# A change to a kernel

A Trainium2 kernel in raw Bass. Each change is traced through the code before it is run; then its result is given, and at the end why.

## The inputs

From the reference program:

~~~python
kernel_name = 'mk_gps_d1_gnn_r8_dc9ed9'
~~~

The reference program's inputs, by name, type and shape:

~~~text
x: float32 [6250, 256]
src: int32 [100000]
dst: int32 [100000]
L0_gnn_W: float32 [256, 256]
L0_gnn_b: float32 [256]
L0_mix_wq: float32 [256, 256]
L0_mix_bq: float32 [256]
L0_mix_wk: float32 [256, 256]
L0_mix_bk: float32 [256]
L0_mix_wv: float32 [256, 256]
L0_mix_bv: float32 [256]
L0_mix_wo: float32 [256, 256]
L0_mix_bo: float32 [256]
L0_ffn_gate_w: float32 [256, 8]
L0_ffn_gate_b: float32 [8]
L0_ffn_w1: float32 [8, 256, 1024]
L0_ffn_b1: float32 [8, 1024]
L0_ffn_w2: float32 [8, 1024, 256]
L0_ffn_b2: float32 [8, 256]
~~~

## The kernel

This version passes the check below. Parts that the changes do not touch are left out, as marked.

~~~python
from contextlib import ExitStack
import concourse.bass as bass
from concourse import mybir
F32 = mybir.dt.float32
F16 = mybir.dt.float16
I32 = mybir.dt.int32
ALU = mybir.AluOpType
ACT = mybir.ActivationFunctionType
AX = mybir.AxisListType.X
P = 128
D = 256
DK = D // P
DX = D + 1
DC = D - 1
# ... lines 15 to 18 left out
NT = -(-N // P)
LAST = N - (NT - 1) * P
E = 100000
EC = -(-E // P)
G = 4
# ... lines 24 to 30 left out
EQ = -(-EC // (G * BODY)) * BODY
TURNS = EQ // BODY
ECP = EQ * G
PACK = 256
# ... lines 35 to 40 left out
NX = 8
F = 1024
FC = F // P
# ... lines 44 to 48 left out
LO = 2048.0
ROW = D + 4
C_RSTD, C_NMR, C_PRB, C_TOK = D, D + 1, D + 2, D + 3
RB = 6
# ... lines 53 to 58 left out
T0 = 8
LEAD = 3
END = NT + BEHIND
# ... lines 62 to 67 stand in the diff
BIG = 1.0e6
EPS = 1e-5
PAD_DST = 100000.0
MAGIC = 1.5 * 2.0 ** 23
def gps_block(nc, x, src, dst, gnn_w, gnn_b, wq, bq, wk, bk, wv, bv, wo, bo,
              gate_w, gate_b, w1, b1, w2, b2, out):
    table = nc.dram_tensor("table", [NT * P, 2 * D], F16).ap()
    rows = nc.dram_tensor("rows", [ROWS, ROW], F32).ap()
    rows_t = rows.rearrange("(s p) d -> s p d", p=P)
    x_t = x[0:(NT - 1) * P, :].rearrange("(t p) d -> t p d", p=P)
    out_t = out[0:(NT - 1) * P, :].rearrange("(t p) d -> t p d", p=P)
    w1_v = w1.rearrange("e (k p) f -> (e k) p f", p=P)
    with ExitStack() as ctx:
        def sb(name, shape, dt=F32):
            return ctx.enter_context(nc.sbuf_tensor(name, shape, dt))
# ... lines 83 to 104 left out
        new_row = upper_of(64)[0:1, :]
        base_row = upper_of(64)[0:1, :]
# ... lines 107 to 112 stand in the diff
        dif = shared[:, 0:NB * D].rearrange("p (b d) -> p b d", d=D)
        xall = shared[:, x0:x0 + NT * DX].rearrange("p (t d) -> p t d", d=DX)
        at = [RING * D]
        def part_of(n):
            at[0] += n
            assert at[0] <= x0 + NT * DX, at[0] - x0 - NT * DX
            return shared[:, at[0] - n:at[0]]
        ms = part_of(DK * GW).rearrange("p (k n) -> p k n", k=DK)
        bob = part_of(D)
        w1b = part_of(DK * F).rearrange("p (h k f) -> p h k f", h=2, k=DK)
        jrow = part_of(JB * ROW).rearrange("p (a d) -> p a d", a=JB)
        xj = part_of(D)
# ... lines 125 to 136 stand in the diff
        gt = shared[:, set0 + 600:set0 + 600 + DK * D].rearrange("p (k n) -> p k n", k=DK)
        ksr = shared[:, set0 + 1200:set0 + 1200 + D]
# ... lines 139 to 145 left out
        wgs = sb("wgs", [P, DK, GW])
        ks = sb("ks", [P, DK, P])
# ... lines 148 to 150 left out
        xgs = sb("xgs", [P, NT, NX])
        std = sb("std", [P, NT])
# ... lines 153 to 165 stand in the diff
        chunk_id = sb("chunk_id", [P, EBLK])
        chunk_i = sb("chunk_i", [P, EBLK], I32)
# ... lines 168 to 180 left out
        mv = sel_f[:, 0:2 * NT].rearrange("p (t a) -> p t a", a=2)
        rstd = sel_f[:, 2 * NT:3 * NT]
# ... lines 183 to 188 stand in the diff
        row_at = sb("row_at", [P, RB], I32)
        jtok = sb("jtok", [P, FB], I32)
        lg = sb("lg", [P, 5, NX])
# ... lines 192 to 200 left out
        pA = bank("pA")
        pD = bank("pD")
        pT = bank("pT")
        pQ = bank("pQ")
        pH0 = bank("pH0")
        pH1 = bank("pH1")
        pY = bank("pY")
        pX = bank("pX")
# ... lines 209 to 218 stand in the diff
        x_in = [sem(f"x_in{i}") for i in range(BATCHES)]
        block = ctx.enter_context(nc.Block())
        class Chain:
# ... lines 222 to 227 left out
            def mark(self, ins):
                ins.then_inc(self.s, 1)
                self.n += 1
            def wait(self):
                self.eng.wait_ge(self.s, self.at + self.n)
        def hold(eng, name):
            eng.sem_inc(S[name], 1)
# ... lines 235 to 252 left out
        def _(sp):
# ... lines 254 to 275 left out
            sp.dma_start(wks[:, :, D:GW], gate_w.rearrange("(k p) n -> p k n", p=P)).then_inc(S["w_late"], 16)
# ... lines 277 to 291 left out
                sp.dma_start(rows_t[i * ES + 1:i * ES + 1 + JOBS, :, :].rearrange("s p d -> p s d"),
                             empty.rearrange("p (a d) -> p a d", a=1).broadcast_to([P, JOBS, ROW])).then_inc(S["zeroed"], 16)
# ... lines 294 to 306 stand in the diff
                if last:
                    sp.dma_start(out[(NT - 1) * P:N, :], rows_sb[0:LAST, t % RB, 0:D]).then_inc(S["row_st"], 16)
                else:
                    sp.dma_start(out_t[bass.ds(t, 1), :, :].rearrange("t p d -> p (t d)"),
                                 rows_sb[:, bass.ds(t % RB, 1), 0:D].rearrange("p a d -> p (a d)")).then_inc(S["row_st"], 16)
            def stored(t):
                sp.wait_ge(S["row_st"], t * 16 + 16)
                sp.sem_inc(S["row_stored"], 1)
            def load_rows(j, scattered, first=False):
# ... lines 316 to 325 left out
                sp.dma_start(jrow[:, bass.ds(j % JB, 1), :].rearrange("p a d -> p (a d)"),
                             rows_t[bass.ds(tile, 1), :, :].rearrange("t p d -> p (t d)")).then_inc(S["j_in"], 16)
            def load_weights(j, first=False):
                e = load_plan(sp, j, 1)
                for h, (used, name) in enumerate((("h0_ps", "w1a_in"), ("h1_ps", "w1b_in"))):
# ... lines 331 to 333 left out
                    sp.dma_start(w1b[:, h, :, :], w1_v[bass.ds(e * DK, DK), :, h * 512:h * 512 + 512].rearrange("k p f -> p k f")).then_inc(S[name], 16)
            def load_bias(j, first=False):
# ... lines 336 to 339 left out
                sp.dma_start(b2r, b2[bass.ds(e, 1), :].broadcast_to([P, D])).then_inc(S["b2_in"], 16)
            def load_out(e):
                sp.dma_start(w2s[:, bass.ds(e * FC * D, FC * D)].rearrange("p (c d) -> p c d", c=FC),
                             w2[bass.ds(e, 1), :, :].rearrange("e (c p) d -> p (e c) d", p=P)).then_inc(S["w_big"], 16)
            def step(t, rows=True, weights=True, bias=True, big=False):
                if not isinstance(t, int) or 1 <= t <= NT:
# ... lines 346 to 368 stand in the diff
            sp.wait_ge(S["tail_ok"], 1)
            n = sp.value_load(tail_n, min_val=LEAD, max_val=NX * JOBS)
            with sp.Fori(0, n - 2) as i:
# ... lines 372 to 378 left out
            sp.wait_ge(S["fin_sc"], end * 16 + 32)
# ... lines 380 to 382 left out
        def _(g):
            g.memset(edges[:, 0:ESTG].bitcast(I32), int(PAD_DST)).then_inc(S["e_padded"], 1)
            g.memset(edges[:, ESTG:2 * ESTG].bitcast(I32), 0).then_inc(S["e_padded"], 1)
            g.memset(xall[:, NT - 1, 0:D], 0.0).then_inc(S["x_pad"], 1)
            g.iota(iota_i, [[1, P]], base=0, channel_multiplier=0).then_inc(S["iota_ok"], 1)
            g.iota(chunk_i[:, :], [[P, EBLK]], base=0, channel_multiplier=1).then_inc(S["iota_ok"], 1)
# ... lines 389 to 425 left out
                g.sem_inc(S["fin_free"], 1)
# ... lines 427 to 459 left out
                g.sem_inc(S["relayed"], 1)
# ... lines 461 to 506 left out
        def _(a):
# ... lines 508 to 531 left out
            for t in range(NT + 2):
# ... lines 533 to 540 left out
                if t == 3 * NB:
                    for w, b in enumerate((pH0, pH1)):
                        a.wait_ge(S["gw_wide"], w + 1)
                        a.activation(turned_w[:, w, :, :].rearrange("p k n -> p (k n)"), b[:, :], ACT.Copy).then_inc(S["gw_sb"], 1)
            def features(t, b):
                a.wait_ge(S["kb_ok"], t + 1)
                a.activation(kr[:, b, :], kb[:, b, :], ACT.Relu)
                a.activation(kb[:, b, :], kb[:, b, :], ACT.Exp).then_inc(S["ke_ok"], 1)
# ... lines 549 to 558 left out
            a.activation(gt[:, :, :].rearrange("p k n -> p (k n)"), pY[:, :], ACT.Copy)
            a.activation(ksr[0:1, :], pX[0:1, 0:D], ACT.Copy).then_inc(S["gt_ok"], 1)
            a.wait_ge(S["m_ps"], 1)
# ... lines 562 to 584 stand in the diff
            def softmax(t):
                a.wait_ge(S["nmx_ok"], t + 1)
                a.activation(rows_sb[:, t % RB, C_TOK:C_TOK + 1].bitcast(I32), tok_i[:, bass.ds(t, 1)], ACT.Copy)
                a.activation(lg[:, 1, :], lg[:, 0, :], ACT.Exp, bias=sc[:, 4:5], scale=-1.0, accum_out=sc[:, 5:6]).then_inc(S["ex_ok"], 1)
            def job_rows(j):
                a.wait_ge(S["j_in"], j * 16 + 16)
                a.sem_inc(S["act_hold"], 1)
                a.activation(xj, jrow[:, j % JB, 0:D], ACT.Identity,
                             scale=jrow[:, j % JB, C_RSTD:C_RSTD + 1],
                             bias=jrow[:, j % JB, C_NMR:C_NMR + 1]).then_inc(S["xj_ok"], 1)
            def job_bias(j):
                a.wait_ge(S["b2_in"], j * 16 + 16)
                a.sem_inc(S["act_hold"], 1)
                a.activation(b2r, b2r, ACT.Copy, scale=jrow[:, j % JB, C_PRB:C_PRB + 1]).then_inc(S["b2_ok"], 1)
            def columns(t, node, job):
                a.wait_ge(S["t_ps"], t + 1)
                lo, hi = 0 if node else D, 2 * D if job else D
                a.activation(cols[:, lo:hi], pT[:, lo:hi], ACT.Copy).then_inc(S["t_sb"], 1)
            def hidden(j):
                e = load_plan(a, j, 1)
                for h, (name, ph) in enumerate((("h0_ps", pH0), ("h1_ps", pH1))):
                    a.wait_ge(S[name], j + 1)
                    for c in range(FC // 2):
                        ins = a.activation(hs[:, h * FC // 2 + c, :], ph[:, c * P:(c + 1) * P], ACT.Relu,
                                           bias=b1s[:, bass.ds(e * FC + h * FC // 2 + c, 1)])
                    ins.then_inc(S["h_sb"], 1)
            def step(t, turn=True, work=True, out_=True):
# ... lines 612 to 621 stand in the diff
                    deviation(t - 1)
                if out_:
                    job_bias(t - T0 - 1)
                if work:
                    hidden(t - T0)
# ... lines 627 to 639 stand in the diff
            a.wait_ge(S["tail_ok"], 1)
            n = a.value_load(tail_n, min_val=LEAD, max_val=NX * JOBS)
            with a.Fori(0, n - 1) as i:
# ... lines 643 to 651 left out
        def _(pe):
# ... lines 653 to 723 left out
            pe.sem_inc(S["slots"], FIRST)
            pe.sem_inc(S["oh_slots"], OQ - 1)
            with pe.register("held") as at_r, pe.register("pair") as pair_r, pe.register("now") as now_r, pe.register("last") as last_r:
# ... lines 727 to 733 left out
                    pe.sem_inc(S["pe_hold"], 1)
# ... lines 735 to 743 left out
                def sum_start(w):
                    lo = pe.snap(w // PACK)
# ... lines 746 to 748 left out
                    with pe.If(at_ < lo):
                        with pe.Fori(at_, lo) as f:
                            pe.wait_ge(S["relayed"], f + 1)
                            pe.sem_inc(S["slots"], 1)
                        pe.sem_inc(S["pe_hold"], 1)
                    pe.matmul(pA[:, :], zero16, any16, start=True, stop=False)
                def sum_some():
                    now, last = pe.snap(now_r), pe.snap(last_r)
                    with pe.If(now < last):
                        add(now, False)
                        pe.reg_add(now_r, now_r, 1)
                        pe.sem_inc(S["pe_hold"], 1)
                def sum_rest():
                    now, last = pe.snap(now_r), pe.snap(last_r)
                    with pe.If(now < last):
                        with pe.Fori(now, last) as f:
                            add(f, False)
# ... lines 766 to 793 stand in the diff
                    if isinstance(t, int) and t == NT - 1:
                        pe.wait_ge(S["px_free"], NT)
                    for c, m in ((GW, tri16), (GW + NX, ones16)):
                        pe.matmul(pX[:, c:c + NX], m, oh16[:, :], start=True, stop=False)
                        ins = pe.matmul(pX[:, c:c + NX], ones16, cnt16[:, :], start=False, stop=True)
                    return ins
                def expert(j):
                    e = load_plan(pe, j, 1)
                    if not isinstance(j, int) or j >= 1:
                        pe.wait_ge(S["y_sb"], j)
                        pe.sem_inc(S["pe_hold"], 1)
                    for c in range(FC):
                        if c % (FC // 2) == 0:
                            pe.wait_ge(S["h_sb"], j * 2 + (1 if c == 0 else 2))
                            pe.sem_inc(S["pe_hold"], 1)
                        ins = pe.matmul(pY[:, 0:D], hs[:, c, :], w2s[:, bass.ds(e * FC * D + c * D, D)], start=(c == 0), stop=(c == FC - 1))
                    ins.then_inc(S["y_ps"], 1)
                def hidden(j):
                    for h in range(2):
                        pe.wait_ge(S["w1b_in" if h else "w1a_in"], j * 16 + 16)
                        for c in range(FC // 2):
                            for k in range(DK):
                                ins = pe.matmul((pH0, pH1)[h][:, c * P:(c + 1) * P], w1b[:, h, k, c * P:(c + 1) * P],
# ... lines 817 to 826 stand in the diff
                    pe.sem_inc(S["pe_hold"], 1)
                    for k in range(DK):
                        ins = pe.transpose(pT[:, D + k * P:D + (k + 1) * P], xj[:, k * P:(k + 1) * P], ident[:, :])
                    return ins
                def step(t, turn=True, work=True, out_=True):
                    inner = not isinstance(t, int)
                    if inner or 1 <= t <= NT:
                        ins = project_sum(t - 1)
                    else:
                        pe.wait_ge(S["t_sb"], t)
                    if inner or 2 <= t:
# ... lines 838 to 849 stand in the diff
                        hidden(t - T0)
                    if inner or t < NT:
                        ins = turn_sums(t)
                    if turn:
                        ins = turn_rows(t - T0 + 1)
# ... lines 855 to 860 stand in the diff
                    project(t)
                for t in range(NT):
                    if t + KB - 1 < NT:
                        project(t + KB - 1)
                    rows_n, last = (LAST, True) if t == NT - 1 else (P, False)
                    sum_keys(t, t % KB, rows_n, last)
                    if t == RING_X:
                        pe.wait_ge(S["kv_used"], t + KB + 1)
                        pe.sem_inc(S["slots"], RQ - FIRST)
# ... lines 870 to 887 left out
                ins.then_inc(S["kvt_ps"], 1)
                sum_some()
                pe.wait_ge(S["kvt_ok"], 1)
                for k in range(DK):
                    ins = pe.matmul((pQ, pT)[k][:, 0:GW], kvt[:, k, :], wos[:, k, :], start=True, stop=True)
# ... lines 893 to 910 stand in the diff
                pe.wait_ge(S["tail_ok"], 1)
                n = pe.value_load(tail_n, min_val=LEAD, max_val=NX * JOBS)
                with pe.Fori(0, n - 1) as i:
                    j = i + J0
                    expert(j - 1)
                    pe.wait_ge(S["t_sb"], i + END)
                    pe.sem_inc(S["pe_hold"], 1)
                    hidden(j)
                    turn_rows(j + 1).then_inc(S["t_ps"], 1)
                end = pe.value_load(last_job, min_val=J0, max_val=J0 + NX * JOBS)
                expert(n + (J0 - 2))
                pe.wait_ge(S["t_sb"], end + (END - J0))
                pe.sem_inc(S["pe_hold"], 1)
# ... lines 924 to 926 left out
        def _(v):
# ... lines 928 to 946 left out
            def edge_columns(a):
# ... lines 948 to 951 left out
                v.tensor_copy(t[:, 512:ECP], b1_[:, 0:ECP - 512]).then_inc(S["e_copied"], 1)
# ... lines 953 to 956 left out
            def rest(t):
# ... lines 958 to 960 left out
                v.tensor_tensor(dif[:, t % NB, 0:DC], xall[:, t, 0:DC], tall[:, t, 0:DC], ALU.subtract).then_inc(S["ln_dif"], 1)
# ... lines 962 to 967 stand in the diff
                v.sem_inc(S["gc_in"], 1)
            def last_row():
                v.wait_ge(S["w_in"], 16 * 7)
                c.mark(v.tensor_tensor(wgs[:, 0, 0:D], wgs[:, 0, 0:D], w_last, ALU.subtract))
# ... lines 972 to 1070 left out
            def keys(t, b):
                v.wait_ge(S["k_ps"], t + 1)
                c.mark(v.scalar_tensor_tensor(xgs[:, t, :], keys_ps(t)[:, D:GW], std[:, t:t + 1], xgs[:, t, :], ALU.mult, ALU.add))
                v.tensor_tensor(kb[:, b, :], keys_ps(t)[:, 0:D], bks, ALU.add).then_inc(S["kb_ok"], 1)
# ... lines 1075 to 1081 stand in the diff
                v.reg_mov(pair_r, 1)
                def one_hot(ch, wait=True):
                    n = v.snap(pair_r)
                    if wait:
                        v.wait_ge(S["oh_slots"], n)
                    v.tensor_tensor(onehot[:, n % OQ, :, :],
                                    tile_iota[:, :].rearrange("p (a n) -> p a n", a=1).broadcast_to([P, G, P]),
                                    dst_t[:, bass.ds(ch % EQ * G, G)].rearrange("p (g a) -> p g a", a=1).broadcast_to([P, G, P]),
                                    ALU.is_equal).then_inc(S["oh_ready"], 1)
                    v.reg_add(pair_r, pair_r, 1)
                def one_hots(lo, hi, wait=True):
# ... lines 1093 to 1098 left out
                def some():
                    mid, end = v.snap(mid_r), v.snap(end_r)
                    with v.If(mid < end):
                        one_hot(mid)
                        v.reg_add(mid_r, mid_r, 1)
                        v.sem_inc(S["dve_hold"], 1)
                def late():
                    mid, end = v.snap(mid_r), v.snap(end_r)
                    with v.If(mid < end):
                        one_hots(mid, end)
# ... lines 1109 to 1153 stand in the diff
                    v.wait_ge(S["row_free"], t + 1)
# ... lines 1155 to 1162 stand in the diff
                    assert k.n == K["x1_c"]
                    hold(v, "dve_hold")
                    v.bn_aggr(sc[:, 0:2], stats[:, 0, 0, :]).then_inc(S["st_ok"], 1)
                def route(t):
                    k = part("route_c", t)
                    v.wait_ge(S["sd_ok"], t + 1)
# ... lines 1169 to 1174 left out
                    v.tensor_reduce(sc[:, 4:5], lg[:, 0, :], AX, ALU.min).then_inc(S["nmx_ok"], 1)
                    v.wait_ge(S["nmx_ok"], t + 1)
# ... lines 1177 to 1179 left out
                    v.tensor_scalar(oh16[:, :], expert_m8[:, :], sc[:, 6:7], None, ALU.is_equal).then_inc(S["oh_ok"], 1)
                    assert k.n == K["route_c"]
                def place(t):
# ... lines 1183 to 1188 left out
                    v.wait_ge(S["px_ps"], t + 2)
# ... lines 1190 to 1196 left out
                    v.scalar_tensor_tensor(row_at[:, bass.ds(t % RB, 1)], sc[:, 8:9], float(NX * ES * P + P - 1), sc[:, 9:10],
                                           ALU.add, ALU.add).then_inc(S["row_ok"], 1)
                def plan(j, least=float(P)):
# ... lines 1200 to 1204 left out
                    k.mark(v.scalar_tensor_tensor(next_tile_[0:1, :], next_tile_[0:1, :], pout[0:1, 0:1], next_tile_[0:1, :], ALU.is_equal, ALU.add))
                    assert k.n == K["plan_c"], k.n
# ... lines 1207 to 1213 stand in the diff
                    v.sem_inc(S["dve_hold"], 1)
# ... lines 1215 to 1228 stand in the diff
                    v.sem_inc(S["j_free"], 1)
                def step(t, planned=True, job=True):
# ... lines 1231 to 1259 stand in the diff
                v.wait_ge(S["tab_st"], 16 * BATCHES)
                for t in range(NT + 2):
# ... lines 1262 to 1276 left out
                v.wait_ge(S["kvt_ps"], 1)
# ... lines 1278 to 1282 left out
                v.sem_inc(S["kvt_ok"], 1)
                some()
                v.wait_ge(S["ms_ok"], 2)
                v.wait_ge(S["zeroed"], 16 * (NX - 1))
                v.wait_ge(S["scat_done"], 16)
                v.wait_ge(S["bo_in"], 16)
                c(v.tensor_scalar(gbs[:, :], gbs[:, :], -1.0, None, ALU.mult))
                v.sem_inc(S["row_stored"], RB)
                v.sem_inc(S["row_free"], RB - 1)
                v.sem_inc(S["fin_free"], FB - 1)
# ... lines 1293 to 1305 stand in the diff
                c.wait()
                v.wait_ge(S["plan_c"], PLANNED * K["plan_c"])
                c(v.scalar_tensor_tensor(lg[0:1, 0, :], pX[0:1, GW + NX:GW + 2 * NX], float(CAP), first_row[0:1, :], ALU.min, ALU.add))
# ... lines 1309 to 1345 left out
~~~

## The check

Each version is built for the chip and then run in the instruction-level simulator with its race detector on. The run must end, and the outputs must be finite and agree with the reference within bounds. A version can fail by a data race, a semaphore race, a deadlock, NaN or inf, wrong values, a read of memory that it has not written, or a refusal by the build. The simulator fills memory that was never written with NaN and refuses most reads of bytes that still belong to an earlier tile.

## Change 1, to the kernel above

~~~diff
--- before.py
+++ after.py
@@ -62,6 +62,10 @@
 J0 = END - T0
 PLANNED = J0 + LEAD
 JB = 4
+TICKS_OF = (8, 7, 5, 5, 4, 4, 4, 3, 2, 2, 2, 2, 2)
+TICK0 = [sum(TICKS_OF[:t]) for t in range(len(TICKS_OF) + 1)]
+ATT = len(TICKS_OF)
+assert TICK0[-1] == NT + 1 and ATT > T0 + 1
 FB = 4
 PB = 8
 GW = D + NX
@@ -107,6 +111,7 @@
         bvs = upper_of(D)
         thr = upper_of(64)[:, 0:NT]
         xts = sb("xts", [P, NT, DK, P])
+        base = xts[:, :, :, :].rearrange("p t k n -> p t (k n)")
         shared = sb("shared", [P, FIRST * G * D + NT * DX])
         x0 = FIRST * G * D
         gathered = shared[:, 0:RING * D].bitcast(F16).rearrange("p (s d) -> p s d", d=2 * D)
@@ -125,12 +130,12 @@
         cols = part_of(2 * D)
         st, xjt = cols[:, 0:D], cols[:, D:2 * D]
         hs = part_of(F).rearrange("p (c n) -> p c n", c=FC)
-        y = part_of(3 * D).rearrange("p (a d) -> p a d", a=3)
+        y = part_of(2 * D).rearrange("p (a d) -> p a d", a=2)
         fin = part_of(FB * D).rearrange("p (a d) -> p a d", a=FB)
         b2r = part_of(D)
         qr, qe, qf, qn = part_of(D), part_of(D), part_of(D), part_of(D)
-        ss = part_of(D)
-        tb = part_of(D)
+        ss = part_of(2 * D)
+        dn = part_of(D)
         xres = part_of(D)
         set0 = RING * D + DK * GW + D
         gs = shared[:, set0:set0 + DK * DX].rearrange("p (k n) -> p k n", k=DK)
@@ -153,13 +158,14 @@
         bqs = sb("bqs", [P, DK])
         gbs = sb("gbs", [P, NX])
         ident = sb("ident", [P, P])
+        ident_lo = sb("ident_lo", [P, P])
         tri = sb("tri", [P, P])
         c16 = sb("c16", [P, 4, P], F16)
         zero16, ones16, tri16 = c16[:, 0, :], c16[:, 1, :], c16[:, 2, :]
         any16 = c16[:, :, :].rearrange("p a b -> p (a b)")
         expert_m8 = sb("expert_m8", [P, NX])
         eps = sb("eps", [P, 2])
-        src_t = sb("src_t", [P, ECP], I32)
+        src_t = sb("src_t", [P, ECP], mybir.dt.uint16)
         dst_t = sb("dst_t", [P, ECP])
         cmin = sb("cmin", [P, EBLK])
         cmax = sb("cmax", [P, EBLK])
@@ -183,6 +189,7 @@
         iota_i = tile_iota[:, :].bitcast(I32)
         stats = sb("stats", [P, 2, NB, 6])
         deg = sb("deg", [P, 2])
+        finite = sb("finite", [P, D], I32)
         rdeg = sb("rdeg", [P, 2])
         rows_sb = sb("rows_sb", [P, RB, ROW])
         empty = rows_sb[:, 0, :]
@@ -209,10 +216,10 @@
         names = """w_in wg_ok w_late w_more w_big consts iota_ok ident_ok e_src e_dst e_padded e_f32 e_ps e_copied e_bound e_bt e_lohi
           e_rowps e_row e_newps e_new e_baseps spans_ok idx_ok x_pad zeroed tab_st rows_z ln_stats ln_std ln_rs ln_xn ln_xv
           xt_ps xt_sb ln_hi ln_dif ln_lo gw_wide gw_sb gc_in gc_ps gc_ok k_ps kb_ok ke_ok kk_ok kv_used gs_ok gt_ps gt_ok
-          kvt_ps kvt_ok m_ps ms_ok bo_in slots relayed oh_slots oh_ready agg_done rdeg_ok ah_ok s_ok xr_in tb_ok
-          qd_ps qe_ok qf_ok dn_ok qn_ok px_ps px_free t_ps t_sb x1_ok st_ok sd_ok nmx_ok ex_ok oh_ok row_ok row_st
+          kvt_ps kvt_ok m_ps ms_ok bo_in slots relayed oh_slots oh_ready agg_done rdeg_ok ah_ok xr_in xo_ok
+          d_ps q_ps o_ps qe_ok qf_ok dn_ok qn_ok px_ps px_free t_ps t_sb x1_ok st_ok sd_ok nmx_ok ex_ok oh_ok row_ok row_st
           row_stored row_free scat_done plan_ok tail_ok w1a_in w1b_in b2_in j_in j_free xj_ok h0_ps h1_ps h_sb y_ps y_sb
-          fin_ok fin_sc fin_free dve_c tile_c agg_c share_c x1_c route_c place_c plan_c post_c b2_ok sp_hold act_hold dve_hold
+          fin_ok fin_sc fin_free dve_c tile_c agg_c share_c out_c x1_c route_c place_c plan_c post_c b2_ok sp_hold act_hold dve_hold
           pool_hold pe_hold""".split()
         S = {n: sem(n) for n in names}
         landed = [sem(f"landed{j}") for j in range(RQ)]
@@ -294,13 +301,20 @@
             sp.wait_ge(S["ms_ok"], 2)
             sp.dma_start(bob, bo.partition_broadcast(P)).then_inc(S["bo_in"], 16)
             sp.dma_start(xres, x_t[0, :, :]).then_inc(S["xr_in"], 16)
-            def load_res(t, last=False):
-                sp.wait_ge(S["tb_ok"], t)
+            def load_res(i, last=False):
+                sp.wait_ge(S["xo_ok"], i)
                 hold(sp, "sp_hold")
                 if last:
                     sp.dma_start(xres[0:LAST, :], x[(NT - 1) * P:N, :]).then_inc(S["xr_in"], 16)
                 else:
-                    sp.dma_start(xres, x_t[bass.ds(t, 1), :, :].rearrange("t p d -> p (t d)")).then_inc(S["xr_in"], 16)
+                    sp.dma_start(xres, x_t[bass.ds(i, 1), :, :].rearrange("t p d -> p (t d)")).then_inc(S["xr_in"], 16)
+            def load_res_of(t):
+                lo, hi = max(TICK0[t], 1), min(TICK0[t + 1], NT - 1)
+                if lo < hi:
+                    with sp.Fori(lo, hi) as i:
+                        load_res(i)
+                if TICK0[t] <= NT - 1 < TICK0[t + 1]:
+                    load_res(NT - 1, True)
             def store_x1(t, last=False):
                 sp.wait_ge(S["x1_ok"], t + 1)
                 hold(sp, "sp_hold")
@@ -346,23 +360,24 @@
                     store_x1(t - 1, isinstance(t, int) and t == NT)
                 if rows:
                     load_rows(t - T0 + 2, t * 16 - 16, rows == "first")
-                if not isinstance(t, int) or t + 1 < NT:
-                    load_res(t + 1, isinstance(t, int) and t + 1 == NT - 1)
                 if weights:
                     load_weights(t - T0 + 1, weights == "first")
                 if bias:
                     load_bias(t - T0, bias == "first")
                 if big:
                     load_out(t)
+                if isinstance(t, int) and t < ATT:
+                    load_res_of(t)
                 if not isinstance(t, int) or 1 <= t <= NT:
                     stored(t - 1)
-            step(0, False, False, False, True)
-            with sp.Fori(1, T0 - 2) as t:
+            for t in range(T0 - 2):
                 step(t, False, False, False, True)
             step(T0 - 2, "first", False, False, True)
             step(T0 - 1, True, "first", False, True)
             step(T0, True, True, "first")
-            with sp.Fori(T0 + 1, NT - 2) as t:
+            for t in range(T0 + 1, ATT):
+                step(t)
+            with sp.Fori(ATT, NT - 2) as t:
                 step(t)
             for t in range(NT - 2, END):
                 step(t)
@@ -562,23 +577,32 @@
             for k in range(DK):
                 a.activation(ms[:, k, :], (pQ, pT)[k][:, 0:GW], ACT.Copy).then_inc(S["ms_ok"], 1)
             def ready(t):
-                a.wait_ge(S["rdeg_ok"], t + 1)
+                a.wait_ge(S["agg_done"], t + 1)
                 a.sem_inc(S["act_hold"], 1)
-                a.activation(ss, pA[:, 0:D], ACT.Copy, scale=rdeg[:, 0:1]).then_inc(S["ah_ok"], 1)
-            def query(t, den=True):
-                if isinstance(t, int) and t == 0:
-                    a.wait_ge(S["qd_ps"], 1)
-                else:
-                    a.wait_ge(S["qf_ok"], t)
+                if not isinstance(t, int) or t > 0:
+                    a.wait_ge(S["rdeg_ok"], t)
                     a.sem_inc(S["act_hold"], 1)
-                    a.wait_ge(S["qd_ps"], t + 1)
+                a.activation(ss, pA[:, :], ACT.Copy).then_inc(S["ah_ok"], 1)
+            def query(i):
+                a.wait_ge(S["q_ps"], i + 1)
+                a.sem_inc(S["act_hold"], 1)
                 for out_, f in ((qr, ACT.Relu), (qe, ACT.Exp)):
                     for k in range(DK):
                         ins = a.activation(out_[:, k * P:(k + 1) * P], pQ[:, k * P:(k + 1) * P], f, bias=bqs[:, k:k + 1])
                 ins.then_inc(S["qe_ok"], 1)
-            def divisor(t):
-                a.wait_ge(S["qd_ps"], t + 2)
-                a.activation(qn, pQ[:, D:2 * D], ACT.Identity, bias=eps[:, 1:2]).then_inc(S["dn_ok"], 1)
+            def tick(i):
+                a.wait_ge(S["d_ps"], i + 1)
+                a.sem_inc(S["act_hold"], 1)
+                a.activation(dn, pT[:, 0:D], ACT.Identity, bias=eps[:, 1:2]).then_inc(S["dn_ok"], 1)
+                if not isinstance(i, int) or i + 1 < NT:
+                    query(i + 1)
+            def ticks_of(t):
+                lo, hi = TICK0[t], min(TICK0[t + 1], NT - 1)
+                if lo < hi:
+                    with a.Fori(lo, hi) as i:
+                        tick(i)
+                if lo <= NT - 1 < TICK0[t + 1]:
+                    tick(NT - 1)
             def deviation(t):
                 a.wait_ge(S["st_ok"], t + 1)
                 a.activation(sd[:, 0:1], sc[:, 1:2], ACT.Sqrt, bias=eps[:, 0:1]).then_inc(S["sd_ok"], 1)
@@ -612,10 +636,6 @@
                 inner = not isinstance(t, int)
                 if inner or t < NT:
                     ready(t)
-                if inner or t + 1 < NT:
-                    query(t + 1)
-                if inner or t < NT:
-                    divisor(t)
                 if turn:
                     job_rows(t - T0 + 1)
                 if inner or 1 <= t <= NT:
@@ -627,13 +647,16 @@
                 columns(t, inner or t < NT, turn)
                 if inner or 1 <= t <= NT:
                     softmax(t - 1)
+                if not inner and t < ATT:
+                    ticks_of(t)
             query(0)
-            step(0, False, False, False)
-            with a.Fori(1, T0 - 1) as t:
+            for t in range(T0 - 1):
                 step(t, False, False, False)
             step(T0 - 1, True, False, False)
             step(T0, True, True, False)
-            with a.Fori(T0 + 1, NT - 1) as t:
+            for t in range(T0 + 1, ATT):
+                step(t)
+            with a.Fori(ATT, NT - 1) as t:
                 step(t)
             for t in range(NT - 1, END):
                 step(t)
@@ -766,28 +789,54 @@
                         pe.sem_inc(S["pe_hold"], 1)
                     add(last, True)
                     pe.reg_mov(at_r, last)
-                def query(t):
+                def query(i):
                     for m in range(DK):
                         for k in range(DK):
                             ins = pe.matmul(pQ[:, m * P:(m + 1) * P], wqs[:, k, m * P:(m + 1) * P],
-                                            xts[:, bass.ds(t, 1), k, :].rearrange("p t n -> p (t n)"),
+                                            xts[:, bass.ds(i, 1), k, :].rearrange("p t n -> p (t n)"),
                                             start=(k == 0), stop=(k == DK - 1))
-                    return ins
-                def divisor(t):
+                    ins.then_inc(S["q_ps"], 1)
+                def divisor():
                     for m in range(DK):
-                        ins = pe.matmul(pQ[:, D + m * P:D + (m + 1) * P], ks[:, m, :], qf[:, m * P:(m + 1) * P], start=True, stop=True)
-                    return ins
+                        ins = pe.matmul(pT[:, m * P:(m + 1) * P], ks[:, m, :], qf[:, m * P:(m + 1) * P], start=True, stop=True)
+                    ins.then_inc(S["d_ps"], 1)
+                def attend():
+                    for m in range(DK):
+                        pe.matmul(pD[:, 0:GW], qn[:, m * P:(m + 1) * P], ms[:, m, :], start=(m == 0), stop=False)
+                    pe.matmul(pD[:, 0:D], tri[0:1, :], bob[0:1, :], start=False, stop=True).then_inc(S["o_ps"], 1)
+                def tick(i):
+                    inner = not isinstance(i, int)
+                    if inner or i < NT:
+                        pe.wait_ge(S["qf_ok"], i + 1)
+                        pe.sem_inc(S["pe_hold"], 1)
+                        divisor()
+                    if inner or i + 1 < NT:
+                        query(i + 1)
+                    if inner or i >= 2:
+                        pe.wait_ge(S["xo_ok"], i - 1)
+                        pe.sem_inc(S["pe_hold"], 1)
+                    if not inner and i == NT:
+                        pe.wait_ge(S["qn_ok"], NT)
+                    if inner or i >= 1:
+                        attend()
+                    sum_some()
+                def ticks_of(t):
+                    pe.wait_ge(S["t_sb"], t + 1)
+                    for i in range(TICK0[t], min(TICK0[t + 1], 2)):
+                        tick(i)
+                    lo, hi = max(TICK0[t], 2), min(TICK0[t + 1], NT - 1)
+                    if lo < hi:
+                        with pe.Fori(lo, hi) as i:
+                            tick(i)
+                    for i in range(max(TICK0[t], NT - 1), TICK0[t + 1]):
+                        tick(i)
                 def project_sum(t):
                     pe.wait_ge(S["t_sb"], t + 1)
                     pe.sem_inc(S["pe_hold"], 1)
-                    pe.wait_ge(S["qn_ok"], t + 1)
                     if not isinstance(t, int) or t >= 1:
-                        pe.sem_inc(S["pe_hold"], 1)
                         pe.wait_ge(S["px_free"], t)
-                    pe.matmul(pX[:, 0:GW], st[:, 0:P], wgs[:, 0, :], start=True, stop=False)
-                    pe.matmul(pX[:, 0:GW], st[:, P:D], wgs[:, 1, :], start=False, stop=False)
-                    for m in range(DK):
-                        ins = pe.matmul(pX[:, 0:GW], qn[:, m * P:(m + 1) * P], ms[:, m, :], start=False, stop=(m == DK - 1))
+                    for k in range(DK):
+                        ins = pe.matmul(pX[:, 0:GW], st[:, k * P:(k + 1) * P], wgs[:, k, :], start=(k == 0), stop=(k == DK - 1))
                     return ins
                 def count(t):
                     pe.wait_ge(S["oh_ok"], t + 1)
@@ -817,10 +866,13 @@
                                                 xjt[:, k * P:(k + 1) * P], start=(k == 0), stop=(k == DK - 1))
                         ins.then_inc(S["h1_ps" if h else "h0_ps"], 1)
                 def turn_sums(t):
-                    pe.wait_ge(S["s_ok"], t + 1)
+                    pe.wait_ge(S["ah_ok"], t + 1)
                     pe.sem_inc(S["pe_hold"], 1)
+                    if isinstance(t, int) and 1 <= t <= ATT:
+                        pe.wait_ge(S["dn_ok"], min(TICK0[t], NT))
                     for k in range(DK):
-                        ins = pe.transpose(pT[:, k * P:(k + 1) * P], ss[:, k * P:(k + 1) * P], ident[:, :])
+                        pe.matmul(pT[:, k * P:(k + 1) * P], ss[:, k * P:(k + 1) * P], ident[:, :], start=True, stop=False)
+                        ins = pe.matmul(pT[:, k * P:(k + 1) * P], ss[:, D + k * P:D + (k + 1) * P], ident_lo[:, :], start=False, stop=True)
                     return ins
                 def turn_rows(j):
                     pe.wait_ge(S["xj_ok"], j + 1)
@@ -838,12 +890,6 @@
                         ins = count(t - 2)
                     if inner or t >= 1:
                         ins.then_inc(S["px_ps"], 1)
-                    if inner or t < NT:
-                        pe.wait_ge(S["qf_ok"], t + 1)
-                        pe.sem_inc(S["pe_hold"], 1)
-                        if inner or t + 1 < NT:
-                            query(t + 1)
-                        divisor(t).then_inc(S["qd_ps"], 1)
                     if out_:
                         expert(t - T0 - 1)
                     if work:
@@ -855,6 +901,8 @@
                     ins.then_inc(S["t_ps"], 1)
                     if inner or t + 1 < NT:
                         sum_start(load_span(t + 1))
+                        if not inner and t < ATT:
+                            ticks_of(t)
                         sum_rest()
                 sum_start(load_span(0))
                 for t in range(KB - 1):
@@ -893,18 +941,17 @@
                 ins.then_inc(S["m_ps"], 1)
                 sum_some()
                 pe.wait_ge(S["ms_ok"], 2)
-                query(0).then_inc(S["qd_ps"], 1)
+                query(0)
                 sum_some()
                 sum_rest()
-                step(0, False, False, False)
-                step(1, False, False, False)
-                with pe.Fori(2, T0 - 1) as t:
+                for t in range(T0 - 1):
                     step(t, False, False, False)
                 step(T0 - 1, True, False, False)
                 step(T0, True, True, False)
                 pe.wait_ge(S["w_big"], 16 * NX)
-                step(T0 + 1)
-                with pe.Fori(T0 + 2, NT - 1) as t:
+                for t in range(T0 + 1, ATT):
+                    step(t)
+                with pe.Fori(ATT, NT - 1) as t:
                     step(t)
                 for t in range(NT - 1, END):
                     step(t)
@@ -962,6 +1009,7 @@
             def gate_columns():
                 c.mark(v.memset(new_row[:, :], 0.0))
                 c.mark(v.memset(wide_b[:, 0, :, :], 1.0))
+                c.mark(v.tensor_scalar(ident_lo[:, :], ident[:, :], 1.0 / LO, None, ALU.mult))
                 for k in range(DK):
                     c.mark(v.tensor_copy(wide_b[:, 1, k, :], gbias[:, k:k + 1].broadcast_to([P, P])))
                 c.wait()
@@ -1075,7 +1123,7 @@
             def features(t, b):
                 v.wait_ge(S["ke_ok"], t + 1)
                 v.scalar_tensor_tensor(kr[:, b, :], kb[:, b, :], 1.0, kr[:, b, :], ALU.min, ALU.add).then_inc(S["kk_ok"], 1)
-            K = {"agg_c": 2, "share_c": 1, "x1_c": 2, "route_c": 6, "place_c": 6, "tile_c": 1, "plan_c": 5, "post_c": 4}
+            K = {"agg_c": 2, "share_c": 1, "out_c": 1, "x1_c": 2, "route_c": 6, "place_c": 6, "tile_c": 1, "plan_c": 5, "post_c": 4}
             def part(name, t):
                 return Chain(v, S[name], t * K[name])
             with v.register("pair_v") as pair_r, v.register("first") as first_r, v.register("early_end") as mid_r, v.register("end") as end_r:
@@ -1109,45 +1157,73 @@
                         v.sem_inc(S["dve_hold"], 1)
                 def next_tile(t):
                     load_ends(t + 1)
+                    v.wait_ge(S["agg_done"], t + 1)
+                    v.sem_inc(S["dve_hold"], 1)
                     v.wait_ge(S["oh_ready"], v.snap(pair_r))
                     v.sem_inc(S["dve_hold"], 1)
                     p = part("tile_c", t)
                     p(v.tensor_scalar(tile_iota[:, :], tile_iota[:, :], float(P), None, ALU.add))
                     early()
-                def queries(t):
-                    if not isinstance(t, int) or t > 0:
-                        v.wait_ge(S["qn_ok"], t)
+                def queries(i):
+                    if not isinstance(i, int) or i >= 1:
+                        v.wait_ge(S["qn_ok"], i)
                         hold(v, "dve_hold")
-                    v.wait_ge(S["qe_ok"], t + 1)
+                    v.wait_ge(S["qe_ok"], i + 1)
                     v.scalar_tensor_tensor(qf, qe, 1.0, qr, ALU.min, ALU.add).then_inc(S["qf_ok"], 1)
-                def shares(t):
-                    k = part("share_c", t)
-                    v.wait_ge(S["qf_ok"], t + 1)
-                    hold(v, "dve_hold")
-                    v.wait_ge(S["dn_ok"], t + 1)
-                    hold(v, "dve_hold")
-                    k(v.reciprocal(qn, qn))
+                def shares(i):
+                    k = part("share_c", i)
+                    v.wait_ge(S["qf_ok"], i + 1)
+                    hold(v, "dve_hold")
+                    v.wait_ge(S["dn_ok"], i + 1)
+                    hold(v, "dve_hold")
+                    k(v.reciprocal(dn, dn))
                     assert k.n == K["share_c"]
-                    v.tensor_tensor(qn, qf, qn, ALU.mult).then_inc(S["qn_ok"], 1)
+                    if not isinstance(i, int) or i >= 1:
+                        hold(v, "dve_hold")
+                        v.wait_ge(S["o_ps"], i)
+                        hold(v, "dve_hold")
+                    v.tensor_tensor(qn, qf, dn, ALU.mult).then_inc(S["qn_ok"], 1)
+                def result(i):
+                    k = part("out_c", i)
+                    v.wait_ge(S["o_ps"], i + 1)
+                    hold(v, "dve_hold")
+                    v.wait_ge(S["xr_in"], i * 16 + 16)
+                    hold(v, "dve_hold")
+                    k.mark(v.tensor_tensor(xgs[:, i, :], pD[:, D:GW], xgs[:, i, :], ALU.add))
+                    assert k.n == K["out_c"]
+                    v.tensor_tensor(base[:, i, :], pD[:, 0:D], xres, ALU.add).then_inc(S["xo_ok"], 1)
+                def tick(i):
+                    inner = not isinstance(i, int)
+                    if inner or i < NT:
+                        shares(i)
+                    if inner or i + 1 < NT:
+                        queries(i + 1)
+                    if inner or i >= 1:
+                        result(i - 1)
+                def ticks_of(t):
+                    for i in range(TICK0[t], max(TICK0[t], 1) + (t > 0)):
+                        tick(i)
+                    lo, hi = max(TICK0[t], 1) + (t > 0), min(TICK0[t + 1], NT - 1)
+                    if lo < hi:
+                        with v.Fori(lo, hi) as i:
+                            tick(i)
+                            some()
+                    for i in range(max(lo, NT - 1), TICK0[t + 1]):
+                        tick(i)
+                        some()
                 def degrees(t):
                     k = part("agg_c", t)
-                    v.wait_ge(S["agg_done"], t + 1)
-                    hold(v, "dve_hold")
-                    k.mark(v.tensor_scalar(deg[:, 0:1], pA[:, DC:D], 1.0, None, ALU.max))
-                    k(v.tensor_scalar(deg[:, 1:2], pA[:, DC:D], 1.0, LO, ALU.max, ALU.mult))
+                    v.wait_ge(S["ah_ok"], t + 1)
+                    hold(v, "dve_hold")
+                    k.mark(v.tensor_scalar(deg[:, 0:1], ss[:, DC:D], 1.0, None, ALU.max))
+                    k(v.tensor_scalar(deg[:, 1:2], ss[:, DC:D], 1.0, -1.0, ALU.max, ALU.mult))
                     assert k.n == K["agg_c"]
                     v.reciprocal(rdeg[:, :], deg[:, :]).then_inc(S["rdeg_ok"], 1)
-                def combine(t):
-                    v.wait_ge(S["ah_ok"], t + 1)
-                    hold(v, "dve_hold")
-                    v.scalar_tensor_tensor(ss, pA[:, D:2 * D], rdeg[:, 1:2], ss, ALU.mult, ALU.add).then_inc(S["s_ok"], 1)
-                def residual(t):
-                    v.wait_ge(S["xr_in"], t * 16 + 16)
-                    hold(v, "dve_hold")
-                    v.tensor_tensor(tb, bob, xres, ALU.add).then_inc(S["tb_ok"], 1)
                 def node_out(t):
                     k = part("x1_c", t)
-                    v.wait_ge(S["tb_ok"], t + 1)
+                    v.wait_ge(S["rdeg_ok"], t + 1)
+                    hold(v, "dve_hold")
+                    v.wait_ge(S["xo_ok"], t + 1)
                     hold(v, "dve_hold")
                     v.wait_ge(S["row_stored"], t + 1)
                     hold(v, "dve_hold")
@@ -1155,8 +1231,8 @@
                     hold(v, "dve_hold")
                     v.wait_ge(S["px_ps"], t + 1)
                     hold(v, "dve_hold")
-                    v.tensor_tensor(rows_sb[:, t % RB, 0:D], pX[:, 0:D], tb, ALU.add).then_inc(S["x1_ok"], 1)
-                    k.mark(v.scalar_tensor_tensor(lg[:, 4, :], pX[:, D:GW], -1.0, xgs[:, t, :], ALU.mult, ALU.subtract))
+                    v.scalar_tensor_tensor(rows_sb[:, t % RB, 0:D], pX[:, 0:D], rdeg[:, 0:1], base[:, t, :], ALU.mult, ALU.add).then_inc(S["x1_ok"], 1)
+                    k.mark(v.scalar_tensor_tensor(lg[:, 4, :], pX[:, D:GW], rdeg[:, 1:2], xgs[:, t, :], ALU.mult, ALU.subtract))
                     v.wait_ge(S["x1_ok"], t + 1)
                     hold(v, "dve_hold")
                     k(v.bn_stats(stats[:, 0, 0, :], rows_sb[:, t % RB, 0:D]))
@@ -1207,7 +1283,7 @@
                     v.tensor_copy(planw[0:1, bass.ds(j % PB, 1)], pout[0:1, 0:1]).then_inc(S["plan_ok"], 1)
                 def post(j):
                     k = part("post_c", j)
-                    y1, mask, yc = y[:, 0, :], y[:, 1, :].bitcast(I32), y[:, 2, :]
+                    y1, mask, yc = y[:, 0, :], finite[:, :], y[:, 1, :]
                     v.wait_ge(S["y_ps"], j + 1)
                     v.sem_inc(S["dve_hold"], 1)
                     v.wait_ge(S["b2_ok"], j + 1)
@@ -1215,14 +1291,14 @@
                     v.scalar_tensor_tensor(y1, pY[:, 0:D], jrow[:, j % JB, C_PRB:C_PRB + 1], b2r, ALU.mult, ALU.add).then_inc(S["y_sb"], 1)
                     v.wait_ge(S["y_sb"], j + 1)
                     v.sem_inc(S["dve_hold"], 1)
+                    v.wait_ge(S["fin_free"], j + 1)
+                    v.sem_inc(S["dve_hold"], 1)
                     k.mark(v.tensor_scalar(mask, y1, 0.0, 0.0, ALU.mult, ALU.is_equal))
                     k(v.tensor_scalar(yc, y1, -1.0e4, 1.0e4, ALU.max, ALU.min))
                     k(v.scalar_tensor_tensor(yc, y1, 0.0, yc, ALU.min, ALU.max))
                     hold(v, "dve_hold")
                     k(v.copy_predicated(yc, mask, y1))
                     assert k.n == K["post_c"], k.n
-                    v.wait_ge(S["fin_free"], j + 1)
-                    v.sem_inc(S["dve_hold"], 1)
                     v.tensor_copy(jtok[:, bass.ds(j % FB, 1)], jrow[:, j % JB, C_TOK:C_TOK + 1].bitcast(I32))
                     v.tensor_tensor(fin[:, j % FB, :], yc, jrow[:, j % JB, 0:D], ALU.add).then_inc(S["fin_ok"], 1)
                     v.wait_ge(S["fin_ok"], j + 1)
@@ -1231,29 +1307,24 @@
                     inner = not isinstance(t, int)
                     if inner or t < NT:
                         late()
-                        degrees(t)
                     if inner or t + 1 < NT:
                         next_tile(t)
-                    if inner or t < NT:
-                        combine(t)
                     if inner or 1 <= t <= NT:
                         node_out(t - 1)
+                    if inner or t < NT:
+                        degrees(t)
                     if inner or t >= 2:
                         place(t - 2)
                     if planned:
                         plan(t - T0 + LEAD, 1.0 if isinstance(t, int) and t == END - 1 else float(P))
                     if inner or t >= 1:
                         v.sem_inc(S["px_free"], 1)
-                    if inner or t < NT:
-                        shares(t)
-                    if inner or t + 1 < NT:
-                        queries(t + 1)
-                    if inner or t < NT:
-                        residual(t)
                     if inner or 1 <= t <= NT:
                         route(t - 1)
                     if job:
                         post(t - T0 - 1)
+                    if not inner and t < ATT:
+                        ticks_of(t)
                 v.sem_inc(S["oh_ready"], 1)
                 load_ends(0)
                 early()
@@ -1293,13 +1364,13 @@
                 v.sem_inc(S["j_free"], JB)
                 queries(0)
                 some()
-                step(0, False, False)
-                step(1, False, False)
-                with v.Fori(2, T0 - LEAD) as t:
+                for t in range(T0 - LEAD):
                     step(t, False, False)
-                with v.Fori(T0 - LEAD, T0 + 1) as t:
+                for t in range(T0 - LEAD, T0 + 1):
                     step(t, True, False)
-                with v.Fori(T0 + 1, NT - 1) as t:
+                for t in range(T0 + 1, ATT):
+                    step(t)
+                with v.Fori(ATT, NT - 1) as t:
                     step(t)
                 for t in range(NT - 1, END):
                     step(t)
~~~

### Trace

1. Hunks in order.
- Constants `TICKS_OF`, `TICK0`, `ATT` = 13, with one assert of two conditions.
- `base`, a view of `xts`; `y` loses D, `ss` gains D, `tb` becomes `dn`.
- New `ident_lo`, `finite`; `src_t` becomes uint16.
- Semaphores: `s_ok`, `tb_ok`, `qd_ps` go; `xo_ok`, `d_ps`, `q_ps`, `o_ps`, `out_c` arrive.
- SP: `load_res` moves to per-tick loops; step loops partly unrolled.
- ACT: `ready` copies all of pA; `query`, `tick`, `ticks_of`.
- PE: `query`, `divisor` (into pT), `attend` (into pD), `tick`; `project_sum` drops attention; `turn_sums` becomes four matmuls.
- DVE: `ident_lo`, `next_tile` wait, `shares`, `result`, `tick`, `degrees`, `node_out`, `post`, step order, unrolled loops.

2. Constants. The sums are 8, 15, 20, 25, 29, 33, 37, 40, 42, 44, 46, 48, 50. The assert needs NT = 49, so N is at most 6272. That fits uint16 and agrees with 50 = NT + 1. ATT = 13 > 9 holds.

3. Space. Inside `shared`: y −256, ss +256, tb to dn 0, so the `part_of` assert is unchanged. Separate tensors: `finite` +1024 B, `ident_lo` +512 B, together 1536 B. `src_t` saves 2·ECP, and ECP is at least EC = 782, so at least 1564 B. The total does not grow.

4. `src_t` as uint16. Its writer `v.tensor_copy(t[:, 512:ECP], ...)` can cast, and the values fit. The lines that use it as gather indices are left out, so whether they accept this dtype cannot be read here.

5. PE ticks, t=0: i = 0, 1 unrolled, then Fori 2..7. t=1: 8..14. t=11: 46, 47. t=12: lo = hi = 48, then `range(48, 50)` gives 48 and 49. ACT: t=0 gives 0..7, t=12 gives only 48. DVE: t=0 gives 0, then Fori 1..7; t=11 gives 46, then Fori 47; t=12 gives 48, then 49. The engines agree; tick 49 holds only attention 48 and result 48.

6. Does `attend()` in tick i read qn of item i−1 after it is written? PE waits for qf_ok ≥ i+1. That increment comes from DVE `queries(i)`, which first waits `v.wait_ge(S["qn_ok"], i)`. The needed value is implied. At i = 49 there is no query, and `pe.wait_ge(S["qn_ok"], NT)` stands in.

7. Is qn overwritten too soon? `shares(i)` waits o_ps ≥ i, counting attends 0..i−1. PE tick i makes the i-th attend without needing `shares(i)`: its waits are qf_ok i+1 and xo_ok i−1, both from DVE tick i−1. No cycle at i=2: xo_ok 1 comes from `result(0)` in DVE tick 1, which needs o_ps 1 from PE tick 1.

8. PSUM banks. pQ: query(i+1) follows qf_ok i+1, which follows qe_ok i+1, after ACT read it. pT: divisor(i) follows qf_ok i+1, hence qn_ok i, hence dn_ok i. The first divisor of a step follows t_sb t+1. `turn_sums(t)` waits dn_ok TICK0[t]: 8 at t=1, min(50, 49) = 49 at t=13. pD: attend for i−1 waits xo_ok i−1, after `result(i-2)` read the bank. pA: `sum_start` for t+1 follows the ah_ok t+1 wait in `turn_sums`, and DVE no longer reads pA.

9. Accumulation flags. In `turn_sums` each column half opens with start=True and closes before the next opens, so clearing the bank's bits harms no open group. The Trainium skill's PSUM page says start clears bits and not data; half 0 survives. In `attend` the m=0 matmul starts 264 columns, m=1 adds, and the bias matmul adds on 0:D. Columns D:GW are in no matmul with stop=True, which that page gives no observable effect on hardware.

10. Is row 0 of `tri` all ones, so bob reaches every token? Its construction is left out. `place` adds `NX * ES * P + P - 1`, while each expert's region begins one tile in (`i * ES + 1`). A first token lands at offset P only if its rank is 1, an inclusive prefix, so tri[0, m] = 1 for all m. This is inferred but consistent. bob has landed: DVE waits bo_in before `queries(0)`, and PE waits qf_ok before any attend.

11. SBUF reuse. qf is rewritten by queries(i+1) after dn_ok i+1 (PE has read it) and qn_ok i+1. qr and qe are rewritten after q_ps i+2, behind qf_ok i+1. dn is rewritten after d_ps i+2, behind qf_ok i+2 and so qn_ok i+1. ss at `ready(t)` waits rdeg_ok t for DVE's read, and agg_done t+1, raised by PE work after `turn_sums(t-1)`. `base[:, i]` overwrites xts tile i only after o_ps i+1, long after query(i) was drained through qe_ok.

12. xres. SP step 0 loads 1..7, each after xo_ok i. DVE ticks 0..7 give results 0..6, so xo_ok 7 permits load 7. Step 1 loads 8..14; result(7) uses load 7. Step 12 has an empty loop, then `load_res(NT - 1, True)` after xo_ok 48. Only one DMA is in flight on xr_in. `stored(t-1)` now sits behind these loads, but rows are preloaded by RB = 6, so DVE step t does not need it.

13. `node_out(t-1)` needs xo_ok t. After step 0 it is 7, after step 11 it is 47, after step 12 it is 49. rdeg comes from `degrees(t-1)`; `degrees(t)` now follows `node_out(t-1)`, whose reads have been waited for through x1_ok and its chain. The xgs write in `result` is only marked, but the following DVE op raises xo_ok; the ScalarE/VectorE queues are strict FIFO per the skill's PSUM page. That page does not literally state completion order, while the in-order accumulation of marks leaves this a small doubt.

14. Values. Old: ss normalised, then projected. New: raw sum plus lo/LO, projected, multiplied by 1/max(deg, 1): the same linear map. ident_lo = 1/2048 = 1/LO. Gate: rdeg[:, 1] = −1/deg, so pX·(−1/deg) − (xgs + pD gate) equals the old negated sum. The bias enters 0:D only, as before.

15. `ident_lo` reads `ident` in `gate_columns`; whether DVE has waited for ident there is left out. PE's use follows `c.wait()` and gc_in.

16. One-hots. For t ≥ 1, DVE's first tick has no `some()`, while PE runs `sum_some()` after every tick. PE's j-th such call needs at most the j-th one-hot of its tile, and the first E come from `early()`. With E ≥ 1 the one-hot is likely there in time, since the PE work that DVE tick i waits for (divisor, query and attend) is issued before `sum_some`. `early` is left out; its role is to prefill. The added `agg_done` wait in `next_tile` comes after `late()` has supplied the tile's one-hots, so no cycle opens.

17. `post`: the mask moves to `finite`, I32 of the same shape. fin_free is waited earlier in the same step, but `post(j)` still has its predecessors' Pool work alone ahead of it. yc at y[:, 1] does not overlap y1.

18. Weighing. No printed line yields a failure. The riskiest new access is PE's read of qn in `attend` with no direct wait; `v.wait_ge(S["qn_ok"], i)` in `queries` closes it. Residual risk lies in unseen lines: uint16 gather indices, the ident wait, and `early`'s count. The forecast is a pass.

Verdict before the run: it passes the check (chance of passing: 75 in 100).

### Result

The version passed the check. It also gave the right result on a Trainium2 chip.

## Why change 1 passed

A near version failed with a data race:

~~~text
PsumBankConflict: PSUM bank conflict (core 0): Activation READ(pQ) and the earlier PE WRITE(pQ) both use PSUM bank 3, partitions 0-31, and nothing orders them: the earlier instruction is PE instruction #467 and engine Activation is only synchronized with PE instructions through #465.
Prior Instruction I-8609 :  PE Matmult out=[dt.float32@pQ_set+128:[[512, 128], [1, 128]]] in=[dt.float32@xts_set+128:[[12544, 128], [1, 128]], dt.float32@wqs_set+384:[[512, 128], [1, 128]]] start_tensor_calc=False stop_tensor_calc=True tile_size=(128, 128) tile_position=(0, 0)  update:S[q_ps]++1
[cut]
~~~

From that version to this one (the hunks that bear on the fault; 6 others are left out):

~~~diff
--- before.py
+++ after.py
@@ -584,8 +585,8 @@
                 a.activation(ss, pA[:, :], ACT.Copy).then_inc(S["ah_ok"], 1)
             def query(i):
-                for k in range(DK):
-                    a.wait_ge(S["q_ps"], i * DK + k + 1)
-                    a.sem_inc(S["act_hold"], 1)
-                    for out_, f in ((qr, ACT.Relu), (qe, ACT.Exp)):
+                a.wait_ge(S["q_ps"], i + 1)
+                a.sem_inc(S["act_hold"], 1)
+                for out_, f in ((qr, ACT.Relu), (qe, ACT.Exp)):
+                    for k in range(DK):
                         ins = a.activation(out_[:, k * P:(k + 1) * P], pQ[:, k * P:(k + 1) * P], f, bias=bqs[:, k:k + 1])
                 ins.then_inc(S["qe_ok"], 1)
@@ -593,5 +594,5 @@
                 a.wait_ge(S["d_ps"], i + 1)
                 a.sem_inc(S["act_hold"], 1)
-                a.activation(dn, pQ[:, D:2 * D], ACT.Identity, bias=eps[:, 1:2]).then_inc(S["dn_ok"], 1)
+                a.activation(dn, pT[:, 0:D], ACT.Identity, bias=eps[:, 1:2]).then_inc(S["dn_ok"], 1)
                 if not isinstance(i, int) or i + 1 < NT:
                     query(i + 1)
@@ -795,8 +796,8 @@
                                             xts[:, bass.ds(i, 1), k, :].rearrange("p t n -> p (t n)"),
                                             start=(k == 0), stop=(k == DK - 1))
-                        ins.then_inc(S["q_ps"], 1)
+                    ins.then_inc(S["q_ps"], 1)
                 def divisor():
                     for m in range(DK):
-                        ins = pe.matmul(pQ[:, D + m * P:D + (m + 1) * P], ks[:, m, :], qf[:, m * P:(m + 1) * P], start=True, stop=True)
+                        ins = pe.matmul(pT[:, m * P:(m + 1) * P], ks[:, m, :], qf[:, m * P:(m + 1) * P], start=True, stop=True)
                     ins.then_inc(S["d_ps"], 1)
                 def attend():
~~~

The easiest place to break is ScalarE reading one half of `pQ` while TensorE still fills the other. PE `query(i)` issues four matmuls into this one bank, two for m=0 and two for m=1. `ins.then_inc(S["q_ps"], 1)` stands after both loops, so `a.wait_ge(S["q_ps"], i + 1)` covers all four, since matmuls complete in order.

The near version incremented after each half and waited for `i * DK + k + 1`, so ACT could read half 0 during half 1's writes. The message fits: the write is at `pQ_set+128` with weights at `wqs_set+384`, which is m=1, k=1, instruction #467. ACT was synchronized only through #465, the last matmul of m=0. The columns are disjoint but the bank is the same, and the message and the skill's PSUM page both count by bank and quadrant. The exact ACT read is not named; it is likely half 0.

The near version also read the divisor from `pQ[:, D:2 * D]` after `d_ps`, while `query(i + 1)` could write that bank. Here the divisor is in `pT`. That second conflict was not run in isolation. In the other direction, `qf_ok` i+1, behind `qe_ok` i+1, holds back `query(i + 1)` until ACT has read.

The trace in hindsight. The forecast was right. Step 8 decided it, but only in part: it showed that PE does not overwrite `pQ` before ACT has read it, and never asked whether ACT starts reading before the m=1 matmuls end, which is the near version's fault. One claim in step 8 is false: `turn_sums` has no `dn_ok` wait at t=13, since that step runs inside `pe.Fori(ATT, NT - 1)`, where t is not an int, and the wait is issued only for t=1 to 12. `pe.wait_ge(S["qn_ok"], NT)` in PE tick 49 is enough to order `turn_sums(13)` after ACT's last divisor read from `pT`, because `shares(48)` waits for `dn_ok` 49; the wait for `ah_ok` in `turn_sums(13)` covers it too. The conclusions of the other steps hold. Steps 4, 15 and 16 rested on left-out lines (gather index dtype, the wait for `ident`, the count from `early`), and step 10 inferred `tri`'s first row. The pass shows these doubts did no harm in the tested run, and the correct chip result agrees for the values; neither proves the inferred reasons. Step 16's missing `some()` also applies to t=0, whose tick 0 has none.

To carry over. When a change moves a semaphore increment or wait among matmuls that fill parts of one PSUM bank, check that the reader waits for the last write into that bank in its quadrants, and not only for the columns it reads.
